# A change to a kernel

A Trainium2 kernel in raw Bass. Each change is traced through the code before it is run; then its result is given, and at the end why.

## The inputs

From the reference program:

~~~python
kernel_name = 'mk_prb_d1_jaxref_r4_1b933d'
~~~

The reference program's inputs, by name, type and shape:

~~~text
L0_attn_x: float32 [8, 1024, 256]
L0_attn_w_qkv: float32 [256, 768]
L0_attn_b_qkv: float32 [768]
L0_attn_w_out: float32 [256, 256]
L0_attn_b_out: float32 [256]
L0_ffn_W_Q: float32 [256, 256]
L0_ffn_W_K: float32 [256, 256]
L0_ffn_W_O: float32 [256, 256]
L0_ffn_W_inv: float32 [256, 256]
L0_ffn_V_fwd: float32 [8, 256, 64]
L0_ffn_W_fwd: float32 [8, 256, 64]
L0_ffn_U_fwd: float32 [8, 256, 64]
L0_ffn_b_fwd: float32 [8, 256]
L0_ffn_V_inv: float32 [8, 256, 64]
L0_ffn_W_inv_exp: float32 [8, 256, 64]
L0_ffn_U_inv: float32 [8, 256, 64]
L0_ffn_b_inv: float32 [8, 256]
L0_ffn_router_w1: float32 [256, 256]
L0_ffn_router_b1: float32 [256]
L0_ffn_router_w2: float32 [8, 256]
L0_ffn_router_b2: float32 [8]
L0_ffn_alpha_bi: float32 []
L0_ffn_expert_bias: float32 [8]
~~~

## The kernel

This version passes the check below. Parts that the changes do not touch are left out, as marked.

~~~python
from contextlib import ExitStack
from concourse import mybir
F32 = mybir.dt.float32
F32R = mybir.dt.float32r
BF16 = mybir.dt.bfloat16
I32 = mybir.dt.int32
ALU = mybir.AluOpType
ACT = mybir.ActivationFunctionType
AX_X = mybir.AxisListType.X
P = 128
WINDOW = 64
N_GLOBAL = 4
LN_EPS = 1e-5
MASKED = -1e30
LOWEST = -3e38
RSQRT_START = 0x5F3759DF
class Seq:
    def __init__(self, engine, steps=None):
        self.e, self.steps, self.n, self.met = engine, steps, 0, {}
    def wait_ge(self, sem, count):
        if count > self.met.get(id(sem), 0):
            self.met[id(sem)] = count
            self.e.wait_ge(sem, count)
    def step(self, ins):
        ins.then_inc(self.steps)
        self.n += 1
    def wait_step(self):
        self.wait_ge(self.steps, self.n)
class Plan:
    def __init__(self):
        self.stages, self.count, self.place, self.turn, self.slot = [], {}, {}, {}, {}
    def add(self, kind, *key, uses=()):
        self.stages.append((kind, *key))
        self.count[kind] = self.count.get(kind, 0) + 1
        self.place[(kind, *key)] = self.count[kind]
        for what in uses:
            self.turn[what] = self.turn.get(what, 0) + 1
            self.slot[(kind, *key), what] = self.turn[what]
    def nth(self, kind, *key):
        return self.place.get((kind, *key), 0)
    def use(self, what, kind, *key):
        return self.slot[(kind, *key), what]
# ... lines 43 to 45 left out
):
    NB, S, D = x.shape
    KE, _, R = V_fwd.shape
    HD = 16
    NH = D // HD
    NG = N_GLOBAL
    NL = NH - NG
    KR = KE * R
    DB = D // P
    KB = KR // P
    C = 512
    NC = S // C
    T = C // P
    ST = S // P
    CHUNKS = NB * NC
    SCALE = float(HD) ** -0.5
    BW = P + WINDOW
    HALF = C // 2
    assert DB == 2 and NC == 2 and KR == 512 and NG == 4 and NL % 4 == 0 and C // WINDOW == 8
    COL_Q, COL_K, COL_V = 0, D, 2 * D
    COL_R = 3 * D
    COL_X = COL_R + 2 * D
    COL_C = COL_X + 2 * KR
    NCOL = COL_C + 2 * KR
    G16 = 6 * HD
    KSTK = G16 + 3
    RIGHT = (0, 1, 2, 0, 1, 0)
    STACK = ((slice(0, 3 * HD), None), (slice(3 * HD, 4 * HD), (0, 1)), (slice(4 * HD, 5 * HD), (1, 2)), (slice(5 * HD, 6 * HD), (0, 2)))
    VW = HD + 1
    def tiles(c):
        return [(j, half) for j in range((c + 1) * T) for half in range(2) if (half + 1) * HALF > (j - c * T) * P]
    plan = Plan()
    add, nth, use = plan.add, plan.nth, plan.use
    turns = {"score": 0, "exp": 0, "fold": 0}
    def score_use():
        turns["score"] += 1
        return f"bank{5 + turns['score'] % 2}"
    def exp_use():
        turns["exp"] += 1
        return f"he{turns['exp'] % 4}"
    def fold_use():
        turns["fold"] += 1
        return f"bank{(turns['fold'] - 1) % 8}"
    where = {}
    def add_on(kind, *key, uses):
        add(kind, *key, uses=uses)
        where[(kind, *key)] = [int(u[-1]) for u in uses]
    local_pairs = [(t, pair) for t in range(T) for pair in range(NL // 2)]
    EARLY = 10
    FILLS = 47
    FIRST_LOCAL = 3
    LAST_LOCALS = 2
    def add_lpeak(ch, t, pair):
        add_on("lpeak", ch, t, pair, uses=[score_use()])
    def add_gpeak(ch, t, g):
        for q in range(ch % NC + 1):
            add_on("gpeak", ch, t, g, q, uses=[score_use()])
    def add_turn(ch):
        for k in range(DB):
            add("turn", ch, k, uses=[f"bank{2 + k}"])
    def add_parts(ch):
        for w in (1, 0):
            for b in range(DB):
                add("parts", ch, w, b, uses=[f"bank{2 + b}"])
            add("parts_out", ch, w)
    def add_values(ch):
        for u in range(T // 2):
            add("values", ch, u, uses=[f"bank{2 + u}"])
        add("vshift", ch)
    def add_hidden(ch, j):
        add("hidden", ch, j, uses=[f"bank{(4, 7)[j % 2]}", f"he{j}"])
    NORM = ("moments", "start", "square", "correct", "square", "correct", "square", "correct", "scale")
    def add_norm(ch, i):
        add("norm", ch, i)
# ... lines 120 to 157 left out
    for t, pair in early:
        add_lpeak(0, t, pair)
    for ch in range(CHUNKS):
# ... lines 161 to 166 left out
        def flush(keep):
            while waiting:
                grp = waiting.pop(0)
                tb = 4 if grp in (1, 2) else 2 + grp % 2
                add("cout", ch, grp, uses=[f"bank{tb}", f"craw{grp % 2}"])
            while len(late) > keep:
                unit = late.pop(0)
                if unit[0] == "lav":
# ... lines 175 to 177 left out
                    if half == 1:
                        add("cin", ch, grp)
                        waiting.append(grp)
                else:
                    _, j, half, slots, closes = unit
                    add("gav", ch, j, half, uses=["bank4"] if (j, half) == (0, 0) else [])
                    where["gav", ch, j, half] = [int(u[-1]) for u in slots]
                    if closes:
                        add("cin", ch, 0)
                        waiting.append(0)
        def local_unit(grp, half, i, slots):
            if i < 2:
                he = exp_use()
                slots.append(he)
                add_on("lscore", ch, grp, half, i, uses=[score_use(), he])
            else:
                late.append(("lav", grp, half, slots))
                flush(1)
        side = [("lpeak", t, pair) for t, pair in local_pairs[EARLY:]] + [("found", 0)]
        locals_ = []
        for grp in range(1, 1 + NL // 4):
# ... lines 199 to 216 left out
        def unit_in(unit):
# ... lines 218 to 228 left out
            else:
                local_unit(*unit[1:])
        def fill():
            gone[0] += 1
            upto = min(len(side), len(side) * gone[0] // FILLS)
            for unit in side[gone[1]:upto]:
                unit_in(unit)
            gone[1] = upto
        def add_x(j, midway=None):
            add("x", ch, j, 0, uses=["bank2"])
            if midway:
                midway()
            add("x", ch, j, 1)
        def add_c(j):
            add("c", ch, j, 0, uses=["bank3"])
            fill()
            add("c", ch, j, 1)
# ... lines 246 to 280 left out
        for k, (j, half) in enumerate(tl):
# ... lines 282 to 294 left out
        def early_peaks(n):
            for t, pair in early[:n]:
                add_lpeak(ch + 1, t, pair)
            del early[:n]
# ... lines 299 to 321 left out
    with ctx:
        def sb(name, shape, dt=F32):
            return ctx.enter_context(nc.sbuf_tensor(name, shape, dt))
        def sem(name):
            return ctx.enter_context(nc.semaphore(name))
        WH = sb("WH", [P, DB, NCOL], F32R)
        WL = sb("WL", [P, DB, NCOL], F32R)
        UH = sb("UH", [P, 2 * KB, D], F32R)
        UL = sb("UL", [P, 2 * KB, D], F32R)
        OH = sb("OH", [P, DB, D], F32R)
        OL = sb("OL", [P, DB, D], F32R)
        bias_rows = sb("bias_rows", [KSTK, D], BF16)
        spread = sb("spread", [KSTK, 2 * KB, P], BF16)
        W2 = sb("W2", [P, DB, KE])
        ident = sb("ident", [P, P])
        ident_b = sb("ident_b", [P, P], BF16)
        band = sb("band", [P, 2, BW])
        strip = sb("strip", [P, C])
        mask_l = sb("mask_l", [P, WINDOW], BF16)
        mask_g = sb("mask_g", [P, P], BF16)
# ... lines 342 to 346 left out
        QS_W = NH * C // 2
        KL_W = NL * (C + WINDOW) // 2
        KG_W = NG * S // 2
        PT_W = 2 * 3 * DB * C // 2
        area = sb("area", [P, QS_W + KL_W + KG_W + PT_W])
        at = [0]
        def carve(width):
            a = area[:, at[0]:at[0] + width]
            at[0] += width
            return a
        QS = carve(QS_W).bitcast(BF16).rearrange("p (h t) -> p h t", h=NH)
        KL = carve(KL_W).bitcast(BF16).rearrange("p (h t) -> p h t", h=NL)
        KG = carve(KG_W).bitcast(BF16).rearrange("p (h t) -> p h t", h=NG)
# ... lines 360 to 362 left out
        XH = sb("XH", [P, DB, C], F32R)
        XL = sb("XL", [P, DB, C], F32R)
        CH = sb("CH", [P, DB, C], F32R)
        CL = sb("CL", [P, DB, C], F32R)
# ... lines 367 to 375 left out
        HE = sb("HE", [P, 4, C])
# ... lines 377 to 379 left out
        WT = sb("WT", [KSTK, C], BF16)
        prod = sb("prod", [P, 3, C])
        PH = sb("PH", [P, 2, C], F32R)
        PL = sb("PL", [P, 2, C], F32R)
# ... lines 384 to 393 left out
        PS = ctx.enter_context(nc.psum_tensor("PS", [P, 8, 512], F32))
        parts_d = nc.dram_tensor("parts_d", (2, D, 3, C), BF16, kind="Internal").ap()
        peak_d = [nc.dram_tensor(f"peak_d_{n}", (3 * k, C), BF16, kind="Internal").ap() for n, k in (("local", NL), ("global", NG))]
# ... lines 397 to 399 left out
        def raw(shape):
            return carve(shape[0] * shape[1]).rearrange("p (a b) -> p a b", a=shape[0])
# ... lines 402 to 418 left out
        def column(k):
            return columns[:, k * KE:(k + 1) * KE]
        braw = [[column(2), column(3)], [column(4), column(5)]]
        bvraw = column(6)[:, 4:6]
        TURNS = ((rWI, tWI), (rR1, tR1), (rWO, tWO))
        JOINS = ((rWQ, gQ), (rWK, gK))
        FOLDS = ((rWQ, rV[0], COL_X, KR), (rWK, rV[2], COL_C, KR), (rWQ, tR1, COL_R, D), (gQ, tR1, COL_R + D, D),
                 (gQ, rV[1], COL_X + KR, KR), (gK, rV[3], COL_C + KR, KR))
        bank_read = [sem(f"bank{i}_read_out") for i in range(8)]
        he_read = [sem(f"he{i}_read") for i in range(4)]
        craw_read = [sem(f"craw{i}_read") for i in range(2)]
        phl_read = [sem(f"split{i}_read") for i in range(2)]
        x_in = [sem(f"x_in{i}") for i in range(2)]
        stored = [sem(f"stored{i}") for i in range(2)]
        parts_out = [sem(f"parts_out{i}") for i in range(2)]
        peak_split = [sem(f"peak_split{i}") for i in range(2)]
        peak_turned = [sem(f"peak_turned{i}") for i in range(2)]
        peak_out = [sem(f"peak_out{i}") for i in range(2)]
        peak_in = [sem(f"peak_in{i}") for i in range(2)]
        raw_in = [sem(f"raw_in{i}") for i in range(5)]
        tok_done, turned, xhi, xlo, carried, chi, clo = (sem(n) for n in ("tok_done", "turned", "xhi", "xlo", "carried", "chi", "clo"))
        parts_ps, part1, part3, local_in, global_in, kept = (sem(n) for n in ("parts_ps", "part1", "part3", "local_in", "global_in", "kept"))
        values_ps, vs_in, vs_zero, hidden_ps = (sem(n) for n in ("values_ps", "vs_in", "vs_zero", "hidden_ps"))
        logits_ps, gate_max, gate_exp, gate_split, gate_turned = (sem(n) for n in ("logits_ps", "gate_max", "gate_exp", "gate_split", "gate_turned"))
        x_ps, c_ps, w_ps, phi, plo = (sem(n) for n in ("x_ps", "c_ps", "w_ps", "phi", "plo"))
        lpeaks_ps, gpeaks_ps, lscores_ps, gscores_ps, ctx_turned, ctx_hi, out_ps = (
            sem(n) for n in ("lpeaks_ps", "gpeaks_ps", "lscores_ps", "gscores_ps", "ctx_turned", "ctx_hi", "out_ps"))
        dve_step, pool_step, blank, cleared, selected, readied = (sem(n) for n in ("dve_step", "pool_step", "blank", "cleared", "selected", "readied"))
        columns_ps, biases_in, split_hi, split_lo, turned_w, fold_ps = (sem(n) for n in ("columns_ps", "biases_in", "split_hi", "split_lo", "turned_w", "fold_ps"))
        fold_hi, out_hi, out_lo, bparts_in, bias_in = (sem(n) for n in ("fold_hi", "out_hi", "out_lo", "bparts_in", "bias_in"))
        def psum(i, rows=P, lo=0, hi=512):
            return PS[0:rows, i, lo:hi]
        def out_half(t):
            return psum(t // 2, lo=(t % 2) * D, hi=(t % 2 + 1) * D)
        def two(ap, lo):
            return ap.rearrange("p (a q) -> p a q", a=2)[:, :, lo:]
        N_RAW = [11, 5, 8, 5, 1]
        N_SELECT = 15
        products = [stage for stage in plan.stages if stage[0] in ("alpha", "join", "fold", "bias_row", "fold_u")]
        splits = [stage for stage in plan.stages if stage[0] in ("fold", "fold_u")]
        def product_nth(*stage):
            return products.index(stage) + 1
        def split_nth(*stage):
            return splits.index(stage) + 1
        def bank_of(*stage):
            return where[stage][0]
        def out_of_bank(*stage):
            i = bank_of(*stage)
            return bank_read[i], use(f"bank{i}", *stage)
        def last_local(ch):
            return [stage for stage in plan.stages if stage[0] == "lscore" and stage[1] == ch][-1]
        def last_global(ch):
            return [stage for stage in plan.stages if stage[0] == "gscore" and stage[1] == ch][-1]
        def av_read(*stage):
            i, k = where[stage]
            return he_read[k], use(f"he{k}", *stage)
        def weight_pairs(wcol, src_h, src_l):
            pairs = []
            for k in range(DB):
                wh, wl = WH[:, k, wcol:wcol + P], WL[:, k, wcol:wcol + P]
                pairs += [(wh, src_h[:, k, :]), (wh, src_l[:, k, :]), (wl, src_h[:, k, :])]
            return pairs
        def tensor_program(e):
            q = Seq(e)
            def mms(ps, pairs, first=True, last=True):
                n = len(pairs)
                for k, (a, b) in enumerate(pairs):
                    ins = e.matmul(ps, a, b, start=first and k == 0, stop=last and k == n - 1, skip_group_check=True)
                return ins
            def take(i, *stage):
                q.wait_ge(bank_read[i], use(f"bank{i}", *stage) - 1)
            for stage in plan.stages:
                kind, key = stage[0], stage[1:]
                if kind == "turn":
                    ch, k = key
                    i = 2 + k
                    if ch == 0:
                        q.wait_ge(selected, 2)
                    q.wait_ge(tok_done, ch + 1)
                    take(i, *stage)
# ... lines 499 to 525 left out
                elif kind == "hidden":
                    ch, j = key
                    i = (4, 7)[j % 2]
                    if ch == 0:
                        q.wait_ge(*out_of_bank("fold", 5, 1))
                    take(i, *stage)
                    mms(psum(i), weight_pairs(COL_R + j * P, XH, XL)).then_inc(hidden_ps)
                elif kind == "logits":
                    ch, = key
                    q.wait_ge(bank_read[7], use("bank7", "hidden", ch, 3))
                    for j in range(2 * DB):
                        e.matmul(PS[32 * j:32 * j + KE, 7, :], W2[:, j % DB, :], HE[:, j, :], start=True, stop=True,
                                 skip_group_check=True).then_inc(he_read[j])
                elif kind == "gates":
                    ch, = key
# ... lines 541 to 579 left out
                elif kind == "product":
                    ch, j = key
                    q.wait_ge(bank_read[7], use("bank7", "weight_rows", ch))
                    take(4, *stage)
                    e.matmul(psum(4), spread[:, j, :], WT[:, :], start=True, stop=True).then_inc(w_ps)
                elif kind == "mix":
                    ch, j, part = key
                    h = j % 2
                    if ch == 0 and j == 0:
                        q.wait_ge(*out_of_bank("fold_u", 2 * KB - 1))
                    if part == 0:
                        q.wait_ge(phi, nth("product", ch, j))
                    else:
                        q.wait_ge(plo, nth("product", ch, j))
                    for t in range(T):
                        for u in (UL, UH)[part:] if part else (UH, UL):
# ... lines 596 to 599 left out
                elif kind == "lpeak":
# ... lines 601 to 606 left out
                    for a in range(2):
                        l = 2 * pair + a
                        ins = e.matmul(psum(i, lo=256 * a, hi=256 * a + BW), QS[0:G16, NG + l, t * P:(t + 1) * P],
                                       KL[0:G16, l, t * P:t * P + BW], start=(a == 0), stop=(a == 1), skip_group_check=True)
                    ins.then_inc(lpeaks_ps)
                elif kind == "gpeak":
                    ch, t, g, kq = key
                    i, = where[stage]
                    n = C if kq < ch % NC else (t + 1) * P
                    q.wait_ge(global_in, 128 * (ch + 1))
                    take(i, *stage)
                    e.matmul(psum(i, hi=n), QS[0:G16, g, t * P:(t + 1) * P], KG[0:G16, g, kq * C:kq * C + n], start=True, stop=True).then_inc(gpeaks_ps)
                elif kind == "rows":
                    ch, which = key
                    n = (NL, NG)[which]
                    q.wait_ge(peak_split[which], ch + 1)
                    take(4, *stage)
                    ps = PS[0:3 * n, 4, :].bitcast(BF16)
                    for t in range(T):
                        ins = e.transpose(ps[:, t * P:(t + 1) * P], peak_t[which][:, t, :], ident_b[:, :])
                    ins.then_inc(peak_turned[which])
                elif kind == "lscore":
                    ch, grp, half, pair = key
                    i, _ = where[stage]
                    q.wait_ge(peak_in[0], 16 * (ch + 1))
                    q.wait_ge(pool_step, 2)
                    take(i, *stage)
                    e.matmul(psum(i).rearrange("p (w q) -> p w q", w=8), ident_b[:, :],
                             mask_l[:, :].unsqueeze(1).to_broadcast([P, 8, WINDOW]), start=True, stop=False, skip_group_check=True)
                    for a in range(2):
                        l = 4 * (grp - 1) + 2 * pair + a
                        for w in range(4):
                            k0 = (4 * half + w) * WINDOW
                            ins = e.matmul(psum(i, lo=(4 * a + w) * WINDOW, hi=(4 * a + w + 1) * WINDOW), KL[0:KSTK, l, k0:k0 + P],
                                           QS[0:KSTK, NG + l, k0:k0 + WINDOW], start=False, stop=(a == 1 and w == 3), skip_group_check=True)
                    ins.then_inc(lscores_ps)
                elif kind == "lav":
                    ch, grp, half = key
                    c, slots = ch % NC, where[stage]
                    q.wait_ge(vs_in, 32 * (ch + 1))
                    q.wait_ge(vs_zero, ch // NC + 1)
                    q.wait_ge(bank_read[3], use("bank3", "values", ch, 1))
                    for pair in range(2):
                        q.wait_ge(*out_of_bank("lscore", ch, grp, half, pair))
                    if half == 0:
                        take(7, *stage)
                    for w in range(4):
                        for g in range(4):
                            l = 4 * (grp - 1) + g
                            t_, odd = c * T + 2 * half + w // 2, w % 2
                            v = Va[:, t_, NG + l, :] if odd else Vs[:, 2 * half + w // 2, l, :]
                            q0 = (4 * half + w) * WINDOW
                            e0 = (4 * (g % 2) + w) * WINDOW
                            ins = e.matmul(PS[32 * g:32 * g + VW, 7, q0:q0 + WINDOW], v, HE[:, slots[g // 2], e0:e0 + WINDOW],
                                           start=(half == 0 and w == 0), stop=True, skip_group_check=True)
                            if w == 3 and g % 2 == 1:
                                ins.then_inc(he_read[slots[g // 2]])
                elif kind == "gscore":
                    ch, j, half, pair = key
                    c = ch % NC
                    i, _ = where[stage]
                    lo = max(0, (j - c * T) * P - half * HALF)
                    diag = (j - c * T) * P >= half * HALF
                    q.wait_ge(peak_in[1], 16 * (ch + 1))
                    take(i, *stage)
                    if diag:
                        e.matmul(two(psum(i), lo)[:, :, 0:P], ident_b[:, :], mask_g[:, :].unsqueeze(1).to_broadcast([P, 2, P]),
                                 start=True, stop=False, skip_group_check=True)
                    for a in range(2):
                        g = 2 * pair + a
                        ins = e.matmul(psum(i, lo=HALF * a + lo, hi=HALF * (a + 1)), KG[0:KSTK, g, j * P:(j + 1) * P],
                                       QS[0:KSTK, g, half * HALF + lo:(half + 1) * HALF], start=(a == 0 and not diag), stop=(a == 1),
                                       skip_group_check=True)
                    ins.then_inc(gscores_ps)
                elif kind == "gav":
# ... lines 682 to 685 left out
                    for pair in range(2):
                        q.wait_ge(*out_of_bank("gscore", ch, j, half, pair))
                    if j == 0 and half == 0:
                        take(4, *stage)
# ... lines 690 to 695 left out
                elif kind == "cout":
                    ch, grp = key
                    r, cb, tb = grp % 2, 7 if grp else 4, 4 if grp in (1, 2) else 2 + grp % 2
                    q.wait_ge(bank_read[cb], use("bank7", "lav", ch, grp, 0) if grp else use("bank4", "gav", ch, 0, 0))
                    take(tb, *stage)
                    for t in range(T):
# ... lines 702 to 738 left out
                elif kind in ("alpha", "join", "fold", "bias_row", "fold_u"):
                    i, = where[stage]
                    rows = P
                    if kind == "alpha":
                        q.wait_ge(readied, 1)
                        lefts, rights, n = [ones1], [alpha1], 1
                    elif kind == "join":
                        q.wait_ge(*out_of_bank("turn_w", 2, 1))
                        src, f = JOINS[key[0]][0], key[1]
                        lefts, rights, n = [tWI[:, e_, f * P:(f + 1) * P] for e_ in range(DB)], [src[:, e_, :] for e_ in range(DB)], D
                    elif kind == "fold":
# ... lines 750 to 752 left out
                        if left is gQ or left is gK:
                            q.wait_ge(*out_of_bank("join", 1, 1))
                        lefts, rights = [left[:, e_, d * P:(d + 1) * P] for e_ in range(DB)], [right[:, e_, :] for e_ in range(DB)]
                    elif kind == "bias_row":
# ... lines 757 to 771 left out
        def scalar_program(e):
            q = Seq(e)
            for stage in plan.stages:
# ... lines 775 to 786 left out
                elif kind == "parts":
                    ch, w, b = key
                    q.wait_ge(parts_out[w], 16 * ch)
                    q.wait_ge(parts_ps, nth(*stage))
                    e.activation(parts[:, w, 0 if w else 2, b, :], psum(2 + b), ACT.Identity, bias=(k_bias if w else q_bias)[:, b:b + 1]).then_inc(part1)
                elif kind == "values":
                    ch, u = key
                    i = 2 + u
                    if ch == 0:
                        q.wait_ge(readied, 1)
                    else:
                        q.wait_ge(*av_read(*last_global(ch - 1)))
                        q.wait_ge(vs_in, 32 * ch)
                    q.wait_ge(values_ps, nth(*stage))
                    tt = ch % NC * T + 2 * u
                    e.activation(Va[:, tt:tt + 2, :, 0:HD], psum(i).rearrange("p (a h d) -> p a h d", a=2, h=NH), ACT.Copy).then_inc(bank_read[i])
                elif kind == "hidden":
                    ch, j = key
                    i = (4, 7)[j % 2]
                    q.wait_ge(hidden_ps, nth(*stage))
                    if ch == 0:
                        q.wait_ge(*out_of_bank("bias_row", 2))
                    q.wait_ge(he_read[j], use(f"he{j}", *stage) - 1)
                    e.activation(HE[:, j, :], psum(i), ACT.Gelu, bias=r_bias[:, j % DB:j % DB + 1]).then_inc(bank_read[i])
                elif kind == "logits":
                    ch, = key
# ... lines 813 to 823 left out
                elif kind == "weight_rows":
# ... lines 825 to 828 left out
                    q.wait_ge(w_ps, 2 * KB * ch)
                    e.activation(WT[:, :], PS[0:KSTK, 7, :].bitcast(BF16)[:, 0:C], ACT.Copy).then_inc(bank_read[7])
                elif kind == "x":
                    ch, j, part = key
                    if part == 1:
# ... lines 834 to 836 left out
                        if j >= 3:
                            q.wait_ge(plo, nth("product", ch, j - 3))
                        elif ch:
                            q.wait_ge(plo, nth("product", ch - 1, (6, 7, 5)[j]))
                        e.activation(prod[:, j % 3, :], psum(2), ACT.Copy).then_inc(bank_read[2])
                elif kind == "product":
# ... lines 843 to 861 left out
                elif kind == "lscore":
                    i, k = where[stage]
                    q.wait_ge(lscores_ps, nth(*stage))
                    q.wait_ge(he_read[k], use(f"he{k}", *stage) - 1)
                    e.activation(HE[:, k, :], psum(i), ACT.Exp, scale=SCALE).then_inc(bank_read[i])
                elif kind == "gscore":
                    ch, j, half, pair = key
                    i, k = where[stage]
                    lo = max(0, (j - ch % NC * T) * P - half * HALF)
                    q.wait_ge(gscores_ps, nth(*stage))
                    q.wait_ge(he_read[k], use(f"he{k}", *stage) - 1)
                    e.activation(two(HE[:, k, :], lo), two(psum(i), lo), ACT.Exp, scale=SCALE).then_inc(bank_read[i])
                elif kind == "cin":
                    ch, grp = key
                    r, cb = grp % 2, 7 if grp else 4
                    q.wait_ge(*av_read(*([s for s in plan.stages if s[0] == "lscore" and s[1:3] == (ch, grp)][-1] if grp else last_global(ch))))
                    if ch == 0 and r:
                        q.wait_ge(fold_ps, len(products))
                    q.wait_ge(craw_read[r], use(f"craw{r}", "cout", ch, grp) - 1)
                    e.activation(craw[:, r, :], psum(cb), ACT.Copy).then_inc(bank_read[cb])
                elif kind == "cparts":
# ... lines 883 to 900 left out
                elif kind == "turn_w":
                    n, b = key
                    i, = where[stage]
                    q.wait_ge(turned_w, nth(*stage))
                    e.activation(TURNS[n][1][:, b, :], PS[:, i, 0:D], ACT.Copy).then_inc(bank_read[i])
                elif kind == "join":
# ... lines 907 to 910 left out
                elif kind == "fold":
                    n, d = key
                    i, = where[stage]
                    col, width = FOLDS[n][2:]
                    q.wait_ge(fold_ps, product_nth(*stage))
                    e.activation(WH[:, d, col:col + width], PS[:, i, 0:width], ACT.Copy).then_inc(fold_hi)
                elif kind == "split_out":
                    q.wait_ge(raw_in[3], 16 * N_RAW[3])
                    e.activation(OH[:, :, :], rOUT, ACT.Copy).then_inc(out_hi)
                elif kind == "fold_u":
                    w, j = divmod(key[0], KB)
                    i, = where[stage]
                    q.wait_ge(fold_ps, product_nth(*stage))
                    if w:
                        q.wait_ge(*out_of_bank("alpha"))
                        e.activation(UH[:, key[0], :], PS[:, i, 0:D], ACT.Identity, scale=alphac).then_inc(fold_hi)
                    else:
                        e.activation(UH[:, key[0], :], PS[:, i, 0:D], ACT.Copy).then_inc(fold_hi)
        def vector_program(e):
            q = Seq(e, dve_step)
            found = {}
            for stage in plan.stages:
                kind, key = stage[0], stage[1:]
                if kind == "boot":
                    for view in (l_bias[:, :], rows8b[:, D:D + P]):
                        e.memset(view, 0.0).then_inc(blank)
                    for view, value in ((ident[:, :], 0.0), (ident_b[:, :], 0.0), (band[:, :, :], 0.0), (strip[:, :], 0.0),
                                        (spread[:, :, :], 0.0), (mask_l[:, :], 0.0), (mask_g[:, :], 0.0)):
                        e.memset(view, value).then_inc(cleared)
                elif kind == "norm":
                    ch, i = key
                    c, piece = ch % NC, NORM[i]
                    X = xt[c]
                    v, a1, a2, y = (var[:, k, :] for k in range(4))
                    q.wait_step()
                    if piece == "moments":
                        q.wait_ge(x_in[c], 16 * (ch // NC + 1))
                        q.wait_ge(tok_done, ch)
                        for t in range(T):
                            q.step(e.bn_stats(stats[:, t, :], X[:, t, :]))
                        q.wait_step()
                        for t in range(T):
                            q.step(e.bn_aggr(mv[:, t, :], stats[:, t, :]))
                        q.wait_step()
                        q.step(e.tensor_scalar(v, mv[:, :, 1], LN_EPS, None, ALU.add))
                    elif piece == "start":
                        q.step(e.tensor_scalar(a1.bitcast(I32), v.bitcast(I32), 1, None, ALU.logical_shift_right))
                        q.wait_step()
                        q.step(e.tensor_scalar(y.bitcast(I32), a1.bitcast(I32), -1, RSQRT_START, ALU.mult, ALU.add))
                    elif piece == "square":
                        q.step(e.tensor_tensor(a2, y, y, ALU.mult))
                        q.wait_step()
                        q.step(e.tensor_tensor(a1, a2, v, ALU.mult))
                    elif piece == "correct":
                        q.step(e.tensor_scalar(a2, a1, -0.5, 1.5, ALU.mult, ALU.add))
# ... lines 966 to 972 left out
                elif kind == "turn":
# ... lines 974 to 977 left out
                    if ch:
                        q.wait_ge(part3, nth("parts", ch - 1, 0, k))
                    if ch == 1:
                        q.wait_ge(bias_in, 16 * 15)
# ... lines 982 to 988 left out
                elif kind == "parts":
# ... lines 990 to 992 left out
                    left = rest[:, b, :]
                    q.wait_ge(part1, nth(*stage))
                    q.wait_ge(clo, DB * ch + b + 1)
                    q.wait_ge(carried, DB * (ch // NC) + b + 1)
                    if w == 0:
                        q.wait_ge(part3, nth("parts", ch, 1, b))
                    e.scalar_tensor_tensor(out=left, in0=psum(i), scalar=(k_bias if w else q_bias)[:, b:b + 1], in1=p1,
                                           op0=ALU.add, op1=ALU.subtract).then_inc(bank_read[i])
# ... lines 1001 to 1004 left out
                elif kind == "keep":
                    ch, = key
                    if ch:
                        q.wait_ge(lscores_ps, nth(*last_local(ch - 1)))
                        q.wait_ge(pool_step, 2)
                    else:
                        q.wait_ge(fold_ps, product_nth("bias_row", 2))
                        q.wait_ge(out_hi, 1)
                    if ch % NC == 0:
                        e.memset(KL[0:KSTK, :, 0:WINDOW], 0.0).then_inc(kept)
                    else:
                        e.tensor_copy(KL[0:KSTK, :, 0:WINDOW], KL[0:KSTK, :, C:C + WINDOW]).then_inc(kept)
                elif kind == "lpeak":
                    ch, t, pair = key
                    i, = where[stage]
                    if t == 0 and pair == 0 and ch:
                        q.wait_ge(peak_split[0], ch)
                    q.wait_ge(lpeaks_ps, nth(*stage))
                    which = 1 if ch % NC == 0 and t == 0 else 0
                    for a in range(2):
# ... lines 1025 to 1029 left out
                elif kind == "gpeak":
# ... lines 1031 to 1033 left out
                    if t == 0 and g == 0 and ch:
                        q.wait_ge(peak_split[1], ch)
                    q.wait_ge(gpeaks_ps, nth(*stage))
                    if kq < c:
                        e.tensor_reduce(peak_part[:, t, g:g + 1], psum(i), AX_X, ALU.max).then_inc(bank_read[i])
# ... lines 1039 to 1058 left out
                elif kind == "gates":
# ... lines 1060 to 1071 left out
                    q.wait_step()
                    e.tensor_tensor(g4[0], g4[3], gsum[:, 0, :].unsqueeze(2).to_broadcast([P, 2 * T, KE]), ALU.subtract).then_inc(gate_max)
                elif kind == "gate_parts":
                    ch, = key
# ... lines 1076 to 1097 left out
                elif kind == "product":
                    ch, j = key
                    r = j % 3
                    q.wait_ge(bank_read[2], use("bank2", "x", ch, j, 0))
                    q.wait_ge(w_ps, nth(*stage))
                    e.tensor_tensor(prod[:, r, :], psum(4), prod[:, r, :], ALU.mult).then_inc(bank_read[4])
                    q.wait_ge(bank_read[4], use("bank4", *stage))
                    q.wait_ge(c_ps, nth(*stage))
                    e.tensor_tensor(prod[:, r, :], psum(3), prod[:, r, :], ALU.mult).then_inc(bank_read[3])
                elif kind == "cout":
# ... lines 1108 to 1116 left out
                    e.tensor_tensor(ctok[:, :, grp * 64:(grp + 1) * 64].rearrange("p t (g d) -> p t g d", g=4), raw_t[:, :, :, 0:HD],
                                    cinv[:, r, :, :].unsqueeze(3).to_broadcast([P, T, 4, HD]), ALU.mult).then_inc(bank_read[tb])
                elif kind == "cparts":
                    ch, k = key
                    q.wait_ge(ctx_hi, DB * ch + k + 1)
                    e.tensor_tensor(PL[:, k, :], psum(2 + k), PH[:, k, :].bitcast(F32), ALU.subtract).then_inc(bank_read[2 + k])
                elif kind == "finish":
                    ch, = key
                    X = xt[ch % NC]
# ... lines 1126 to 1132 left out
                elif kind == "consts":
                    for view, value in ((ones1, 1.0), (wstack[:, :, :], 1.0), (Va[:, :, :, :], 1.0)):
                        ins = e.memset(view, value)
                    ins.then_inc(readied)
                    q.wait_ge(selected, N_SELECT)
                    q.step(e.tensor_copy(inv_n[:, :], positions[:, :]))
                    q.wait_step()
# ... lines 1140 to 1143 left out
                    for w in range(2):
                        l_at = slice(64 * w, 64 * w + KE)
                        e.tensor_tensor(l_bias[l_at, 0:1], l_bias[l_at, 0:1], l_bias[l_at, 1:2], ALU.add).then_inc(readied)
                elif kind == "split_qkv":
                    for n, col in enumerate((COL_K, COL_Q, COL_V)):
# ... lines 1149 to 1164 left out
                elif kind == "bias_row":
                    w, = key
                    i, = where[stage]
                    q.wait_ge(fold_ps, product_nth(*stage))
                    q.wait_ge(*out_of_bank("alpha"))
                    if w < 2:
                        q.wait_ge(split_lo, 3)
# ... lines 1172 to 1176 left out
                elif kind == "bias_parts":
                    for w in range(3):
                        src = brow[w]
                        for p in range(3):
# ... lines 1181 to 1185 left out
                            else:
                                q.wait_ge(*out_of_bank("bias_row", w))
                            if p < 2:
                                q.step(e.tensor_tensor(brest[w][p], src, bpart[w][p], ALU.subtract))
                                q.wait_step()
                                src = brest[w][p]
                elif kind == "fold_u":
                    w, j = divmod(key[0], KB)
                    i, = where[stage]
                    q.wait_ge(fold_hi, split_nth(*stage))
                    if w:
                        e.scalar_tensor_tensor(out=UL[:, key[0], :], in0=PS[:, i, 0:D], scalar=alphac, in1=UH[:, key[0], :].bitcast(F32),
                                               op0=ALU.mult, op1=ALU.subtract).then_inc(bank_read[i])
                    else:
                        e.tensor_tensor(UL[:, key[0], :], PS[:, i, 0:D], UH[:, key[0], :].bitcast(F32), ALU.subtract).then_inc(bank_read[i])
        def gpsimd_program(e):
            q = Seq(e, pool_step)
            def select(view, pattern, base, cm, op=ALU.is_ge, fill=MASKED, after=0):
                q.wait_ge(selected, after)
                e.affine_select(out=view, in_=view, compare_op=op, fill=fill, base=base, pattern=pattern, channel_multiplier=cm).then_inc(selected)
            for stage in plan.stages:
                kind, key = stage[0], stage[1:]
                if kind == "boot":
                    q.wait_ge(cleared, 7)
                    for n, view in enumerate((ident[:, :], ident_b[:, :])):
                        select(view, [[1, P]], 0, -1, ALU.not_equal, 1.0)
                    for v in range(2):
                        select(band[:, v, :], [[1, BW]], 0, -1)
                        select(band[:, v, :], [[-1, BW]], WINDOW, 1, after=3 + 2 * v)
                    select(band[:, 1, :], [[1, BW]], -WINDOW, 0, after=6)
                    select(strip[:, :], [[-1, C]], C - P, 1)
                    select(mask_l[:, :], [[-1, WINDOW]], 0, 1)
                    select(mask_l[:, :], [[1, WINDOW]], WINDOW, -1, after=9)
                    select(mask_g[:, :], [[1, P]], 0, -1)
                    for n, first in enumerate((0, 3 * HD, 5 * HD)):
                        view = spread[:, :, :].rearrange("r j (a m) -> r (j a) m", a=2)
                        select(view, [[-1, 4 * KB], [0, R]], -first, 1, ALU.not_equal, 1.0, after=11 + n if n else 0)
                    e.iota(positions[:, :], pattern=[[P, ST]], base=1, channel_multiplier=1).then_inc(selected)
                elif kind == "turn":
                    ch, k = key
                    q.wait_ge(chi, DB * ch + k + 1)
                    e.tensor_tensor(CL[:, k, :], rest[:, k, :], CH[:, k, :].bitcast(F32), ALU.subtract).then_inc(clo)
                elif kind == "vshift":
                    ch, = key
                    if ch % NC == 0:
                        if ch:
                            q.wait_ge(*av_read(*last_local(ch - 1)))
                        e.memset(Vs[0:WINDOW, 0, :, :], 0.0).then_inc(vs_zero)
                elif kind == "settle":
                    q.wait_ge(fold_ps, product_nth("bias_row", 2))
                    q.wait_ge(out_lo, 1)
                    q.step(e.memset(KG[G16:KSTK, :, :], 1.0))
                    q.wait_step()
                    q.step(e.memset(KL[G16:KSTK, :, WINDOW:], 1.0))
                elif kind == "product":
                    ch, j = key
                    q.wait_step()
                    q.wait_ge(phi, nth(*stage))
                    e.tensor_tensor(PL[:, j % 2, :], prod[:, j % 3, :], PH[:, j % 2, :].bitcast(F32), ALU.subtract).then_inc(plo)
        def sync_program(e):
            q = Seq(e)
            def load(dst, src, group):
                e.dma_start(dst, src).then_inc(raw_in[group], 16)
            for stage in plan.stages:
                kind, key = stage[0], stage[1:]
                if kind == "boot":
                    e.dma_start(xt[0][:, :, :], xr[0, 0]).then_inc(x_in[0], 16)
                    q.wait_ge(blank, 2)
                    load(rQKV, w_qkv.rearrange("(b p) d -> p b d", p=P), 4)
                    load(rows8b[:, 0:D], b_inv, 0)
                    load(rows8[:, 0:D], router_w2, 0)
                    load(rows8[:, D:2 * D], b_fwd, 0)
                    load(rows8b[0:6, D:D + P], b_qkv.rearrange("(a b) -> a b", b=P), 0)
                    load(rows8b[6:8, D:D + P], router_b1.rearrange("(a b) -> a b", b=P), 0)
                    load(borow, b_out.rearrange("(a d) -> a d", a=1), 0)
                    load(alpha1, alpha.rearrange("(a d) -> a d", a=1), 0)
                    for w in range(2):
                        l_at = slice(64 * w, 64 * w + KE)
                        load(l_bias[l_at, 0:1], router_b2.rearrange("(k a) -> k a", a=1), 0)
                        load(l_bias[l_at, 1:2], expert_bias.rearrange("(k a) -> k a", a=1), 0)
                    for dst, src in ((rWI, W_inv), (rWQ, W_Q), (rWK, W_K), (rR1, router_w1), (rWO, W_O)):
                        load(dst, src.rearrange("(b p) d -> p b d", p=P), 1)
# ... lines 1268 to 1280 left out
                elif kind == "parts_out":
                    ch, w = key
                    q.wait_ge(part1, nth("parts", ch, w, DB - 1))
                    q.wait_ge(part3, nth("parts", ch, w, DB - 1))
                    q.wait_ge(local_in, 128 * ch)
                    q.wait_ge(global_in, 128 * ch)
                    e.dma_start(parts_d[w].rearrange("(b p) i t -> p i b t", p=P), parts[:, w, :, :, :]).then_inc(parts_out[w], 16)
                elif kind == "stacks":
# ... lines 1289 to 1295 left out
                    elif ch:
                        q.wait_ge(gscores_ps, nth(*last_global(ch - 1)))
                    for w in (1, 0):
                        q.wait_ge(parts_out[w], 16 * (ch + 1))
                        by_head = parts_d[w].rearrange("(h d) i t -> d i h t", d=HD)
                        for rows, i in STACK:
# ... lines 1302 to 1305 left out
                            if reach == "local":
                                e.dma_start(KL[rows, :, WINDOW:] if w else QS[rows, NG:, :], src[:, NG:, :]).then_inc(local_in, 16)
                            else:
                                e.dma_start(KG[rows, :, c * C:(c + 1) * C] if w else QS[rows, 0:NG, :], src[:, 0:NG, :]).then_inc(global_in, 16)
                elif kind == "vshift":
                    ch, = key
# ... lines 1312 to 1315 left out
                    if ch % NC == 0:
                        e.dma_start(Vs[0:WINDOW, 1:T, :, :], Va[WINDOW:P, 0:T - 1, NG:, :]).then_inc(vs_in, 16)
                    else:
                        e.dma_start(Vs[0:WINDOW, :, :, :], Va[WINDOW:P, t0 - 1:t0 + T - 1, NG:, :]).then_inc(vs_in, 16)
                    e.dma_start(Vs[WINDOW:P, :, :, :], Va[0:WINDOW, t0:t0 + T, NG:, :]).then_inc(vs_in, 16)
                elif kind == "bias_in":
                    q.wait_ge(bparts_in, 1)
# ... lines 1323 to 1327 left out
                elif kind == "rows":
# ... lines 1329 to 1334 left out
                    q.wait_ge(peak_out[which], 16 * (ch + 1))
                    e.dma_start(QS[G16:KSTK, lo:lo + n, :], peak_d[which].rearrange("(a h) t -> a h t", h=n)).then_inc(peak_in[which], 16)
                elif kind == "finish":
                    ch, = key
# ... lines 1339 to 1348 left out
_INS = ['L0_attn_x', 'L0_attn_w_qkv', 'L0_attn_b_qkv', 'L0_attn_w_out', 'L0_attn_b_out', 'L0_ffn_W_Q', 'L0_ffn_W_K',
# ... lines 1350 to 1352 left out
def kernel(**inputs):
# ... lines 1354 to 1359 left out
    for name in _INS:
# ... lines 1361 to 1364 left out
        args.append(nc.dram_tensor(f"in_{name}_dram", a.shape, _mybir.dt.from_np(a.dtype), kind="ExternalInput").ap())
    shape = tuple(inputs['L0_attn_x'].shape)
    args.append(nc.dram_tensor("out_0_dram", shape, _mybir.dt.float32, kind="ExternalOutput").ap())
# ... lines 1368 to 1372 left out
~~~

## The check

Each version is built for the chip and then run in the instruction-level simulator with its race detector on. The run must end, and the outputs must be finite and agree with the reference within bounds. A version can fail by a data race, a semaphore race, a deadlock, NaN or inf, wrong values, a read of memory that it has not written, or a refusal by the build. The simulator fills memory that was never written with NaN and refuses most reads of bytes that still belong to an earlier tile.

## Change 1, to the kernel above

~~~diff
--- before.py
+++ after.py
@@ -443,7 +443,7 @@
         x_ps, c_ps, w_ps, phi, plo = (sem(n) for n in ("x_ps", "c_ps", "w_ps", "phi", "plo"))
         lpeaks_ps, gpeaks_ps, lscores_ps, gscores_ps, ctx_turned, ctx_hi, out_ps = (
             sem(n) for n in ("lpeaks_ps", "gpeaks_ps", "lscores_ps", "gscores_ps", "ctx_turned", "ctx_hi", "out_ps"))
-        dve_step, pool_step, blank, cleared, selected, readied = (sem(n) for n in ("dve_step", "pool_step", "blank", "cleared", "selected", "readied"))
+        windowed, dve_step, pool_step, blank, cleared, selected, readied = (sem(n) for n in ("windowed", "dve_step", "pool_step", "blank", "cleared", "selected", "readied"))
         columns_ps, biases_in, split_hi, split_lo, turned_w, fold_ps = (sem(n) for n in ("columns_ps", "biases_in", "split_hi", "split_lo", "turned_w", "fold_ps"))
         fold_hi, out_hi, out_lo, bparts_in, bias_in = (sem(n) for n in ("fold_hi", "out_hi", "out_lo", "bparts_in", "bias_in"))
         def psum(i, rows=P, lo=0, hi=512):
@@ -631,14 +631,12 @@
                     q.wait_ge(peak_in[0], 16 * (ch + 1))
                     q.wait_ge(pool_step, 2)
                     take(i, *stage)
-                    e.matmul(psum(i).rearrange("p (w q) -> p w q", w=8), ident_b[:, :],
-                             mask_l[:, :].unsqueeze(1).to_broadcast([P, 8, WINDOW]), start=True, stop=False, skip_group_check=True)
                     for a in range(2):
                         l = 4 * (grp - 1) + 2 * pair + a
                         for w in range(4):
                             k0 = (4 * half + w) * WINDOW
                             ins = e.matmul(psum(i, lo=(4 * a + w) * WINDOW, hi=(4 * a + w + 1) * WINDOW), KL[0:KSTK, l, k0:k0 + P],
-                                           QS[0:KSTK, NG + l, k0:k0 + WINDOW], start=False, stop=(a == 1 and w == 3), skip_group_check=True)
+                                           QS[0:KSTK, NG + l, k0:k0 + WINDOW], start=(a == 0 and w == 0), stop=(a == 1 and w == 3), skip_group_check=True)
                     ins.then_inc(lscores_ps)
                 elif kind == "lav":
                     ch, grp, half = key
@@ -647,7 +645,7 @@
                     q.wait_ge(vs_zero, ch // NC + 1)
                     q.wait_ge(bank_read[3], use("bank3", "values", ch, 1))
                     for pair in range(2):
-                        q.wait_ge(*out_of_bank("lscore", ch, grp, half, pair))
+                        q.wait_ge(windowed, nth("lscore", ch, grp, half, pair))
                     if half == 0:
                         take(7, *stage)
                     for w in range(4):
@@ -935,7 +933,7 @@
                     for view in (l_bias[:, :], rows8b[:, D:D + P]):
                         e.memset(view, 0.0).then_inc(blank)
                     for view, value in ((ident[:, :], 0.0), (ident_b[:, :], 0.0), (band[:, :, :], 0.0), (strip[:, :], 0.0),
-                                        (spread[:, :, :], 0.0), (mask_l[:, :], 0.0), (mask_g[:, :], 0.0)):
+                                        (spread[:, :, :], 0.0), (mask_l[:, :], -LOWEST), (mask_g[:, :], 0.0)):
                         e.memset(view, value).then_inc(cleared)
                 elif kind == "norm":
                     ch, i = key
@@ -1214,8 +1212,8 @@
                         select(band[:, v, :], [[-1, BW]], WINDOW, 1, after=3 + 2 * v)
                     select(band[:, 1, :], [[1, BW]], -WINDOW, 0, after=6)
                     select(strip[:, :], [[-1, C]], C - P, 1)
-                    select(mask_l[:, :], [[-1, WINDOW]], 0, 1)
-                    select(mask_l[:, :], [[1, WINDOW]], WINDOW, -1, after=9)
+                    select(mask_l[:, :], [[-1, WINDOW]], 0, 1, fill=0.0)
+                    select(mask_l[:, :], [[1, WINDOW]], WINDOW, -1, fill=0.0, after=9)
                     select(mask_g[:, :], [[1, P]], 0, -1)
                     for n, first in enumerate((0, 3 * HD, 5 * HD)):
                         view = spread[:, :, :].rearrange("r j (a m) -> r (j a) m", a=2)
@@ -1237,6 +1235,12 @@
                     q.step(e.memset(KG[G16:KSTK, :, :], 1.0))
                     q.wait_step()
                     q.step(e.memset(KL[G16:KSTK, :, WINDOW:], 1.0))
+                elif kind == "lscore":
+                    ch, grp, half, pair = key
+                    i, k = where[stage]
+                    q.wait_ge(*out_of_bank(*stage))
+                    view = HE[:, k, :].rearrange("p (w q) -> p w q", w=8)
+                    e.tensor_tensor(view, view, mask_l[:, :].unsqueeze(1).to_broadcast([P, 8, WINDOW]), ALU.min).then_inc(windowed)
                 elif kind == "product":
                     ch, j = key
                     q.wait_step()
~~~

### Trace

1. Hunks in order.
   - Hunk 1 creates one more semaphore, `windowed`.
   - Hunk 2 (tensor, `lscore`) drops the mask matmul `ident_b` × `mask_l` into bank 5 or 6. The first score matmul of the stage now has `start=True`.
   - Hunk 3 (tensor, `lav`) replaces the wait on `bank_read[i]` with a wait on `windowed` at `nth("lscore", ...)`.
   - Hunk 4 (vector, boot) fills `mask_l` (BF16, [128, 64]) with `-LOWEST` = 3e38 instead of 0.
   - Hunk 5 (gpsimd, boot) makes both `mask_l` selects fill 0.0 instead of MASKED.
   - Hunk 6 (gpsimd) adds an `lscore` branch: an in-place `ALU.min` of `HE[:, k, :]` with broadcast `mask_l`, incrementing `windowed`.

2. Semaphore `windowed`. It is created before the engine programs, and the tuple has seven names for seven strings. Only the gpsimd branch increments it, once per `lscore` stage. The printed lists come to fewer than the 256 semaphores on the core, of which some are reserved.

3. PSUM flags. Do seven matmuls with `start=False` add onto old data in the bank? The loop gives a=0,w=0 columns 0:64 with start; a=0,w=1 columns 64:128; and so on to a=1,w=3 columns 448:512 with stop. Output partitions are all 128, since `k0:k0 + P` is 128 columns of KL. The Trainium skill (PSUM) states that `first_mm` clears the bits of the whole 2 KiB bank over the quadrants written, and that a matmul without it overwrites where the bit is clear. The first call clears all 512 columns and sets 0:64. Each later call touches its own 64 columns, whose bits are clear, so it overwrites. All 512 columns are written before `ins.then_inc(lscores_ps)`, so the Exp reads nothing stale.

4. Waits that went with the removed matmul. `take(i, *stage)`, `peak_in[0]` and `pool_step` waits remain, ahead of the new first write. Tensor no longer reads `mask_l`, so no tensor wait is owed to it.

5. Mask geometry. The first select keeps 3e38 where p - q >= 0, the second where q + 64 - p >= 0. Partition 0 keeps q=0 only; partition 64 keeps q=0..63; partition 127 keeps q=63 only. The kept set is the same as before, as bases and multipliers are unchanged. 3e38 is finite in BF16, whose largest value is about 3.39e38.

6. Values. Inside the window min(e, 3e38) returns e. Outside it min(e, 0) returns 0, because an exponential is not negative; an infinite exponential also gives 0. Could the Exp produce inf on the way? The row's peak is taken over its window, so an outside key can exceed it, but SCALE is 0.25 and the exponent would need to pass about 88. The input magnitudes are not printed, so this remains a small risk. A key before the sequence start (chunk 0, columns 0:WINDOW of KL set to 0.0) gives exp(0)=1 against `Vs[0:WINDOW, 0]` = 0, ones column included, as before.

7. Is `mask_l` complete when gpsimd reads it? The selects count: ident 1, ident_b 2, band 3 to 7, strip 8, mask_l 9 and 10, mask_g 11, spread 12, 13, 14, iota 15. The second mask_l select waits for 9. The last spread select waits for 11 + 2 = 13, when only 13 have been issued, so gpsimd has itself waited past number 10. The vector memset is behind `q.wait_ge(cleared, 7)`. This closes the read, across Q7 cores too.

8. Legality of the new operand. `HE` is F32 in SBUF, [128, 512] seen as [128, 8, 64]; `mask_l` is BF16 in SBUF with a zero step in the middle dimension. Neither is PSUM, so gpsimd may reach both. In place, output and first input have the same pattern. Shapes match at 8 × 64. The Trainium skill does not list `min` for this engine specifically.

9. HE data flow, first trip. Scalar writes slot k and increments `bank_read[i]`. Gpsimd waits `out_of_bank(*stage)`, where `where[stage][0]` is the bank and the count is this stage's own use, so the Exp has finished. It then rewrites slot k and increments `windowed`. Tensor `lav` waits `windowed` for both pairs, reads, and increments `he_read`. The next scalar writer of slot k waits `he_read[k]` at use - 1, and is therefore behind gpsimd. `hidden` and `gscore` writers of the same slots use the same `he_read` wait. No unordered pair appears.

10. Count of `windowed`. Gpsimd walks `plan.stages` in order and `nth` counts `lscore` stages in that order. For grp 1, half 0 of chunk 0, pairs 0 and 1 are 1 and 2 provided they lead; in any case increment n belongs to stage n, as a single engine produces them all. A later count cannot be reached with an earlier one missing.

11. The dropped tensor wait on `bank_read[5/6]`. Did something else lean on it? `windowed` is raised only after gpsimd saw that same count, so the old ordering is carried through. The next use of the bank makes its own `take`.

12. Deadlock: gpsimd now blocks at each `lscore`. Its other branches are `boot`, `turn` (chi), `vshift`, `settle` and `product` (phi). Waits that point to an earlier stage of the plan cannot form a cycle, because every engine walks one list. The new branch waits on scalar's same stage, which waits on tensor's same stage.

13. Two placements matter. `settle` supplies `pool_step` 2, which tensor `lscore` needs, so `settle` must precede the first `lscore` in the plan. `vshift` for ch=2 waits `av_read(*last_local(1))`, a `lav` that now needs gpsimd's own `lscore`; it must follow the last `lscore` of chunk 1. The plan lines that place both are left out. `settle` waits only on setup folds and `out_lo`, which fits the setup phase. The Va copy for `values` waits `last_global(ch - 1)`, and that does not fix the local order. No printed line puts `vshift` before the last local score, so no cycle can be drawn.

14. Gpsimd neighbours. `product` reads `prod` and `PH` and writes `PL`, `turn` writes `CL`, `vshift` writes `Vs`; none share bytes with `HE` or `mask_l`. Its `wait_step` stays at count 2, since the new instruction does not use `q.step`.

15. Weighing. Bits, mask, counts and HE ordering all close. The riskiest new access is the in-place gpsimd rewrite of `HE[:, k, :]`, closed by `q.wait_ge(windowed, nth("lscore", ch, grp, half, pair))` before the read and `he_read[k]` before the next write. The remaining doubt is a cycle through the unprinted place of `vshift`, then an overflow before the min. The forecast is a pass.

Verdict before the run: it passes the check (chance of passing: 77 in 100).

### Result

The version was refused by the build.

~~~text
AssertionError: tensor_tensor on nc.gpsimd: min with in0 dt.float32, in1 dt.bfloat16 and out dt.float32 has no Pool-engine datapath: with a floating-point out the Pool engine runs only pow, or add, subtract and mult on floating-point inputs (neuron-cc: NCC_IBIR766 "the Pool engine only supports pow/add/subtract/mult for float TensorTensor", or NCC_IXCG966 / NCC_IXCG083 when in0 is a 32- or 64-bit integer); use nc.vector.tensor_tensor
  line 1373, in kernel: mixer_layer(nc, *args)
  line 1351, in mixer_layer: block.gpsimd(gpsimd_program)
  line 1243, in gpsimd_program: e.tensor_tensor(view, view, mask_l[:, :].unsqueeze(1).to_broadcast([P, 8, WINDOW]), ALU.min).then_inc(windowed)
~~~

## Trying a fix

The build refuses the `e.tensor_tensor` in the new `lscore` branch of `gpsimd_program`. It is `ALU.min` with `in0` and `out` the F32 view of `HE` and `in1` the BF16 `mask_l`. For a tensor_tensor with a floating-point output the Pool engine runs only pow, or add, subtract and mult on floating-point inputs. Shapes and memory are not the complaint; the operation is. The last hunk chose it, and hunk 4 supplied its 3e38 cap. A repair needs a permitted operation that leaves window entries alone and zeroes the rest. `ALU.mult` does so with `mask_l` at 1.0 inside and the selects' 0.0 outside. Moving min to vector would also build, but would take the window off Pool. The other printed Pool `tensor_tensor` calls, in `turn` and `product`, already use subtract.

~~~diff
--- before.py
+++ after.py
@@ -934,5 +934,5 @@
                         e.memset(view, 0.0).then_inc(blank)
                     for view, value in ((ident[:, :], 0.0), (ident_b[:, :], 0.0), (band[:, :, :], 0.0), (strip[:, :], 0.0),
-                                        (spread[:, :, :], 0.0), (mask_l[:, :], -LOWEST), (mask_g[:, :], 0.0)):
+                                        (spread[:, :, :], 0.0), (mask_l[:, :], 1.0), (mask_g[:, :], 0.0)):
                         e.memset(view, value).then_inc(cleared)
                 elif kind == "norm":
@@ -1241,5 +1241,5 @@
                     q.wait_ge(*out_of_bank(*stage))
                     view = HE[:, k, :].rearrange("p (w q) -> p w q", w=8)
-                    e.tensor_tensor(view, view, mask_l[:, :].unsqueeze(1).to_broadcast([P, 8, WINDOW]), ALU.min).then_inc(windowed)
+                    e.tensor_tensor(view, view, mask_l[:, :].unsqueeze(1).to_broadcast([P, 8, WINDOW]), ALU.mult).then_inc(windowed)
                 elif kind == "product":
                     ch, j = key
~~~

Mult on floating-point inputs is on the message's permitted list. BF16 holds 1.0 and 0.0 exactly, so window entries keep their values and finite outside entries become zero. Waits and counts stay as they were. A remaining risk is an exponential that overflows outside the window; infinity times zero is NaN where min gave zero. It needs a raw score about 350 above the peak. The unprinted place of `vshift` remains a smaller deadlock risk. A pass is expected. Chance of passing: 83 in 100.

The patched version passed the check.

The run confirms that the build accepts `ALU.mult` on Pool here and that the patched version passes, though it was not run on a chip. The patch cures the fault for the check, and the window stays on Pool after the Exp. It gives up one property: an infinite exponential outside the window would now give NaN, where `ALU.min` would have given 0. "Moving min to vector would also build" follows the message's advice, but no run tested it.

## Why change 1 failed

The rule comes from the build message and concerns the engine together with the operation: a tensor that Pool can reach and a legal pattern do not make every ALU operation available there. Before the change no such instruction existed on Pool. The window entered through the tensor engine's matmul of `ident_b` with `mask_l` into PSUM, ahead of the Exp. Semaphores, PSUM flags and mask geometry play no part in the refusal.

On a chip. The build refuses this version, so no program exists and nothing reaches a chip.

The trace in hindsight. Step 8 went wrong. It checked the memory, shape and pattern of the new operands, left its own doubt about `min` open, and went on as if the instruction were legal. The printed kernel gave a reason to doubt it: no `ALU.min` on gpsimd appears there, and both of its gpsimd tensor_tensor instructions use `ALU.subtract`. That pattern is a hint, while the rule itself comes from the message. Step 15 then left the operation out of its remaining doubts.

Step 13 worried about an extra dependence of `vshift` on the unprinted plan order. The patched version keeps the same `windowed` waits and passes, so no cycle exists there.

To carry over. When a change adds a tensor_tensor with a floating-point output on gpsimd, check the ALU operation and the input dtypes as well as memory and shape: by the message, Pool runs only pow there, or add, subtract and mult on floating-point inputs, so `min` is refused.
